# A change to a kernel

A Trainium2 kernel in raw Bass. Each change is traced through the code before it is run; then its result is given, and at the end why.

## The inputs

From the reference program:

~~~python
kernel_name = 'mk_gnn_resnorm_d4_gnn_r8_260f5a'
~~~

The reference program's inputs, by name, type and shape:

~~~text
x: float32 [1250, 512]
src: int32 [21250]
dst: int32 [21250]
edge_attr_4: float32 [21250, 4]
edge_attr_8: float32 [21250, 8]
L0_gnn_W_gat: float32 [512, 512]
L0_gnn_att_src: float32 [8, 64]
L0_gnn_att_dst: float32 [8, 64]
L0_gnn_gat_bias: float32 [512]
L0_gnn_bn_gamma: float32 [512]
L0_gnn_bn_beta: float32 [512]
L0_gnn_W_skip: float32 [512, 512]
L0_gnn_b_skip: float32 [512]
L1_gnn_W_up0: float32 [128, 128]
L1_gnn_W_up1: float32 [128, 128]
L1_gnn_W_mlp1: float32 [8, 64]
L1_gnn_W_mlp2: float32 [64, 64]
L1_gnn_W_mlp3: float32 [64, 64]
L1_gnn_W_mlp4: float32 [64, 512]
L1_gnn_W_out0: float32 [256, 128]
L1_gnn_W_out1: float32 [256, 128]
L2_gnn_W: float32 [512, 512]
L2_gnn_a: float32 [1024, 1]
L2_gnn_base_w: float32 [512, 512]
L2_gnn_spline_w: float32 [512, 512, 8]
L3_gnn_w: float32 [512, 1024]
~~~

## The kernel

This version passes the check below. Parts that the changes do not touch are left out, as marked.

~~~python
import numpy as np
import concourse.bass as bass
from concourse import mybir
from contextlib import ExitStack
N, D, E = 1250, 512, 21250
H, C = 8, 64
MUL, HID = 128, 64
NP, NB = 125, 10
KT = D // 128
EC = E // NP
GT = 4
GS = GT * 128
G = (E + NB * (GS - 1)) // GS
G += G % 2
RW = 16
R_DL, R_SRCF, R_SRCI, R_Y, R_F = 0, 1, 2, 4, 8
# ... lines 17 to 19 left out
SB = 10
ROUNDS = EC // SB
NSPL = 8
STEP = 2.0 / 5
# ... lines 24 to 30 stand in the diff
NT = G * GT
LEAD = 2
assert NB % WR == 0 and G % 4 == 0
HB = NB // 2
assert E + NDB * 127 <= NT * 128 and G % 4 == 0
assert NP * NB == N and NP * EC == E and ROUNDS * SB == EC and ROUNDS % 2 == 1
class Chain:
    def __init__(self, eng, sem):
        self.eng, self.sem, self.n, self.i, self.per, self.at = eng, sem, 0, None, 0, 0
    def link(self, ins):
        ins.then_inc(self.sem, 1)
        self.at += 1
        if self.i is None:
            self.n, self.at = self.n + self.at, 0
            self.eng.wait_ge(self.sem, self.n)
        else:
            self.eng.wait_ge(self.sem, self.i * self.per + (self.n + self.at))
    def trail(self, ins):
        ins.then_inc(self.sem, 1)
        self.at += 1
        self.eng.wait_ge(self.sem, (0 if self.i is None else self.i * self.per) + (self.n + self.at - 1))
    def enter(self, i, per):
        self.i, self.per, self.at = i, per, 0
# ... lines 54 to 56 left out
        self.i, self.at = None, 0
def build(nc, a, out):
    f32, i32, u32 = mybir.dt.float32, mybir.dt.int32, mybir.dt.uint32
    f32r = mybir.dt.float32r
    bf16, f16, u16 = mybir.dt.bfloat16, mybir.dt.float16, mybir.dt.uint16
# ... lines 62 to 65 left out
    with ctx:
        def sb(name, shape, dt=f32):
            return ctx.enter_context(nc.sbuf_tensor(name, shape, dt))
        def dram(name, shape, dt=f32):
            return nc.dram_tensor(name, shape, dt, kind="Internal").ap()
        def sem(name):
            return ctx.enter_context(nc.semaphore(name))
        recs = dram("recs", ((G + 2) * GS, RW))
# ... lines 74 to 79 left out
        x_sb = sb("x_sb", [NP, NB, D])
        cnt_d = sb("cnt_d", [NP, NB * N], u16)
        cnt_s = sb("cnt_s", [NP, NB, N], u16)
# ... lines 83 to 87 left out
        sel_r = sb("sel_r", [128, 2 * H])
        tot_e, base_e = sb("tot_e", [NP, NDB]), sb("base_e", [NP, NDB])
        ngi_e, ngf_e = sb("ngi_e", [128, NDB], i32), sb("ngf_e", [128, NDB])
        gend_e, gbase_e = sb("gend_e", [128, NDB]), sb("gbase_e", [128, NDB])
        ident = sb("ident", [128, 128])
        upper = sb("upper", [128, 128])
        ones = sb("ones", [128, 192])
        iota_src = sb("iota_src", [128, N], f16)
# ... lines 96 to 104 left out
        def at(off, shape, dt=f32):
            size = int(np.prod(shape[1:]))
            words = size if dt in (f32, f32r, i32, u32) else (size + 1) // 2
            assert off + words <= ARENA
            v = arena[:shape[0], off:off + words]
            if dt != f32:
                v = v.bitcast(dt)
            if len(shape) == 3:
                v = v.rearrange("p (a b) -> p a b", a=shape[1])
            if len(shape) == 4:
                v = v.rearrange("p (a b c) -> p a b c", a=shape[1], b=shape[2])
            return v
        PS = ctx.enter_context(nc.psum_tensor("PS", [128, 8, 512], f32))
        o = [0]
        def nxt(shape, dt=f32):
            v = at(o[0], shape, dt)
            o[0] += int(np.prod(shape[1:]))
            return v
        srci, dsti = nxt([NP, EC], i32), nxt([NP, EC], i32)
        dstf, blk, posf = (nxt([NP, EC]) for _ in range(3))
        pos = nxt([NP, EC], u32)
        mask, cum = nxt([NP, NB, EC]), nxt([NP, NB, EC])
        a4, a8, rec = nxt([NP, EC, 4]), nxt([NP, EC, 8]), nxt([NP, EC, RW])
        EMP = 54
        assert (G + 2) * GS % (128 * EMP) == 0
        empty = nxt([128, EMP, RW])
# ... lines 131 to 137 stand in the diff
        w_gat, w_skip = at(18000, [128, KT, D]), at(20048, [128, KT, D])
        att_d = at(22096, [128, KT, 2 * H])
# ... lines 140 to 146 stand in the diff
        cum_e = cnt_d[:, 0:NDB * EC].bitcast(f16).rearrange("p (b e) -> p b e", b=NDB)
        val_e = at(1020, [NP, NDB, EC], u16)
        sc = sb("sc", [NP, NB, 2 * H])
        rows16 = cnt_s[0:2 * H, 0:2, :].rearrange("p a n -> p (a n)").bitcast(f32)
# ... lines 151 to 154 left out
        c2 = sb("c2", [NP, 2, NB])
        sc8 = sb("sc8", [NP, H, NB])
# ... lines 157 to 168 stand in the diff
        cnt_f = at(1020, [NP, 2, N])
        rec_sb = at(9300, [128, G + 2, GT * RW])
# ... lines 171 to 263 left out
        s_empty_ok = sem("s_empty_ok")
# ... lines 265 to 278 left out
        s_h_cp = sem("s_h_cp")
# ... lines 280 to 303 left out
        s_order_cp = sem("s_order_cp")
        s_order_ps = sem("s_order_ps")
# ... lines 306 to 314 left out
        s_recs_clear = sem("s_recs_clear")
        s_rows_cp = sem("s_rows_cp")
        s_rows_out = sem("s_rows_out")
        s_rows_ps = sem("s_rows_ps")
# ... lines 319 to 323 left out
        s_scattered0 = sem("s_scattered0")
        s_scattered1 = sem("s_scattered1")
        s_silu_ok = sem("s_silu_ok")
        s_skip_cp = sem("s_skip_cp")
        s_skip_ps = sem("s_skip_ps")
        s_sort_ok = sem("s_sort_ok")
        s_lane_ok = sem("s_lane_ok")
        s_lane_cp = sem("s_lane_cp")
        s_wt_ps = sem("s_wt_ps")
        s_sp_free = sem("s_sp_free")
# ... lines 334 to 340 stand in the diff
        s_tot_ok = sem("s_tot_ok")
        s_tpw_ps = sem("s_tpw_ps")
# ... lines 343 to 356 left out
        s_w0_in = sem("s_w0_in")
        s_wl2_in = sem("s_wl2_in")
        s_wl3_in = sem("s_wl3_in")
        s_small_in = sem("s_small_in")
        s_r4_cp = sem("s_r4_cp")
        s_wsp_in0 = sem("s_wsp_in0")
        s_wsp_in1 = sem("s_wsp_in1")
        s_x_in = sem("s_x_in")
        s_x_ok = sem("s_x_ok")
        s_xt1_cp = sem("s_xt1_cp")
        s_xt1_ps = sem("s_xt1_ps")
        s_xt2_cp = sem("s_xt2_cp")
        s_xt2_ps = sem("s_xt2_ps")
# ... lines 370 to 386 left out
        def kview(w):
            return w.rearrange("(k p) n -> p k n", p=128)
        def bass_row(v, p):
            return v.rearrange("(a n) -> a n", a=1).to_broadcast([p, v.shape[0]])
        @block.sync
        def _(sp):
            sp.dma_start(dsti, a["dst"].rearrange("(p e) -> p e", p=NP)).then_inc(s_dst_in, 16)
# ... lines 394 to 414 stand in the diff
                sp.dma_start(w_m3[q * HID:(q + 1) * HID, q * HID:(q + 1) * HID], a["L1_gnn_W_mlp3"]).then_inc(s_small_in, 16)
            for q, name in enumerate(("L0_gnn_gat_bias", "L0_gnn_bn_gamma", "L0_gnn_bn_beta")):
                sp.dma_start(bnp[:, q, :], a[name]).then_inc(s_small_in, 16)
# ... lines 418 to 420 left out
            sp.wait_ge(s_scattered0, 16 * SB * (ROUNDS // 2 + 1))
            sp.wait_ge(s_scattered1, 16 * SB * (ROUNDS // 2))
            sp.dma_start(rec_sb[:], recs.rearrange("(g p t) k -> p g (t k)", p=128, t=GT)).then_inc(s_recs_clear, 16)
# ... lines 424 to 438 left out
            for q in range(2):
                sp.dma_start(UV[:, 1, q, :], uv_rows[1 + q * H:2 + q * H, :].to_broadcast([NP, N])).then_inc(s_uv_in1, 16)
# ... lines 441 to 451 left out
            sp.dma_start(w_o0, kview(a["L1_gnn_W_out0"])).then_inc(s_w1_in, 16)
            sp.dma_start(w_o1, kview(a["L1_gnn_W_out1"])).then_inc(s_w1_in, 16)
# ... lines 454 to 474 left out
            for half in range(2):
                sp.wait_ge(s_sp_free, 10 * half + 1)
                sp.dma_start(w_sp[:, 0, :].rearrange("p (k n) -> p k n", k=KT), kview(a["base_wT"])).then_inc(s_wsp_in0, 16)
# ... lines 478 to 486 left out
            sp.dma_start(w_l3, kview(a["w_l3T"])).then_inc(s_wl3_in, 16)
            for b in range(NB):
                sp.wait_ge(s_x_ok, 3 * NB + b + 1)
                sp.dma_start(out[b * NP:(b + 1) * NP, :], x_sb[:, b, :]).then_inc(s_out_done, 16)
            sp.wait_ge(s_out_done, 16 * NB)
        @block.gpsimd
        def _(pool):
# ... lines 494 to 504 left out
            for r in range(4):
                pool.memset(w64[:, r:r + 1], float(64 ** r))
            pool.memset(gidx[:], 0).then_inc(s_const0, 1)
# ... lines 508 to 513 stand in the diff
                               pattern=[[1, 128]], channel_multiplier=-1)
            pool.affine_select(out=ident[:], in_=ident[:], compare_op=ALU.not_equal, fill=1.0, base=0,
                               pattern=[[-1, 128]], channel_multiplier=1).then_inc(s_consts, 1)
            nq = (G + 2) * GS // (128 * EMP)
# ... lines 518 to 541 stand in the diff
                    pool.wait_ge(s_ft_ps, i * 2 + (q + 1))
                    for hf in range(2):
                        ins = pool.tensor_copy(fsl[:, q, :, hf * 8:hf * 8 + 8],
                                               rec_sb[:, bass.ds(i * 4 + (2 * q + hf), 1), :]
                                               .rearrange("p a (t k) -> p (a t) k", k=RW)[:, :, R_F:R_F + 8])
# ... lines 547 to 549 left out
            with pool.Fori(0, H // 2 - 1) as i:
                pool.wait_ge(s_head_free, i * 2 + 4)
                pool.nop(nofuse=True)
                for q in range(2):
                    pool.dma_start(den_rows[bass.ds(i * 2 + q, 1), :], drow[q * C:q * C + 1, :]).then_inc(s_den_io, 16)
                pool.wait_ge(s_den_io, i * 96 + 32)
                pool.nop(nofuse=True)
                pool.dma_start(dcol[:], den_rows[bass.ds(i * 2, 2), :].rearrange("h (p j) -> p h j", p=NP)).then_inc(s_den_io, 16)
                pool.wait_ge(s_rrow_ok, i + 1)
                pool.nop(nofuse=True)
                pool.dma_start(rec_rows[bass.ds(i * 2, 2), :].rearrange("h (p j) -> p h j", p=NP), rcol[:]).then_inc(s_den_io, 16)
# ... lines 561 to 568 left out
            for sl in range(2):
                pool.wait_ge(s_xup_out0 if sl == 0 else s_xup_out1, 16 * NB // 2)
            def slot_of(m):
                return (m % 2) * GT + m // 2
            with pool.Fori(0, G // 4) as i:
                for par in range(2):
# ... lines 575 to 583 left out
                    for m in range(TP):
# ... lines 585 to 587 left out
                        pool.indirect_dma_start(out=ring[:, m, :], out_offset=None, in_=xup,
                                                in_offset=bass.IndirectOffsetOnAxis(gidx[:, par, slot_of(m):slot_of(m) + 1], 0))\
                            .then_inc(s_gath[m], 16)
            pool.wait_ge(s_sp_free, 2 + 2 * (NSPL + 1))
            for k in range(NB):
                pool.tensor_copy(cnt50[:, k, :], cnt_s[:, k, :]).then_inc(s_p3_ok, 1)
        @block.tensor
        def _(pe):
# ... lines 596 to 614 left out
            def uv_transposes(src, nr, done, b0):
                for b in range(NB):
                    ins = t.transpose(PS[:nr, b0 + b // 4, (b % 4) * NP:(b % 4 + 1) * NP], src[:, b, 0:nr], ident[:NP, :NP])
# ... lines 618 to 640 stand in the diff
                    ins = t.transpose(PS[:, 4 + b % 2, k * 128:k * 128 + NP], x_sb[:, b, k * 128:(k + 1) * 128], ident[:NP, :NP])
                ins.then_inc(s_xt_ps, 1)
# ... lines 643 to 648 left out
            def quad_rows(w, xt, q, bank, done):
                n0, n1 = q * 512, min(N, (q + 1) * 512)
                for k in range(KT):
                    ins = t.matmul(PS[32 * k:32 * k + 32, bank, 0:n1 - n0], w[:, k, :], xt[:, k, n0:n1], start=True, stop=True,
                                   tile_position=(0, 32 * k))
                ins.then_inc(done, 1)
            def row_part(q):
                if q == 2:
# ... lines 657 to 663 stand in the diff
                for k in range(KT):
                    ins = t.transpose(PS[:, 2 + c % 2, k * 128:(k + 1) * 128], w_gat[:, k, c * 128:(c + 1) * 128], ident[:])
                ins.then_inc(s_wt_ps, 1)
            def gat_block(b):
                pe.wait_ge(s_xt_cp, b + 1)
# ... lines 669 to 675 stand in the diff
            for m in range(KT):
                for c in range(KT):
# ... lines 678 to 689 stand in the diff
                    quad_rows(wa, xT, 0, 2, s_r4_ps)
                    quad_rows(wa, xT, 1, 3, s_r4_ps)
                if j == ROUNDS - 3:
                    pe.wait_ge(s_r4_cp, 1)
                    quad_rows(wa, xT, 2, 2, s_r4_ps)
                if j == ROUNDS - 2:
                    pe.wait_ge(s_r4_cp, 3)
                    row_part(0)
# ... lines 698 to 704 stand in the diff
                    ins = t.matmul(PS[0:1, 7, w * (G // 2):(w + 1) * (G // 2)], w64[:, r:r + 1], ind[:, :, 4 * (r % 2) + 2 * w + r // 2],
# ... lines 706 to 708 left out
            pe.wait_ge(s_order_cp, 4)
            def count_groups(g0, pairs):
                with pe.Fori(0, pairs) as i:
                    for par in range(2):
                        pe.wait_ge(s_oh_ok, i * 2 + (g0 + par + 1))
                        pe.wait_ge(s_oha_ok, i * 2 + (g0 + par + 1))
                        pe.wait_ge(s_cnt_left, i * 2 + (g0 + par + 1))
                        for k in range(GT):
                            for q in range(3):
                                n0, n1 = q * 512, min(N, (q + 1) * 512)
                                ins = t.matmul(PS[:NP, 3 * par + q, 0:n1 - n0], oh_dst[:, par * GT + k, 0:NP],
                                               oh_src[:, par * GT + k, n0:n1], start=(k == 0), stop=(k == GT - 1))
                        ins.then_inc(s_cnt_ps, 1)
            def skip_block(b):
                if b >= 2:
                    pe.wait_ge(s_skip_cp, b - 1)
                else:
                    pe.wait_ge(s_h_cp, NB)
                t.matmul(PS[:NP, 6 + b % 2, :], ones[:, 0:NP], b_rows, start=True, stop=False)
# ... lines 728 to 748 stand in the diff
                if b >= 2:
                    pe.wait_ge(s_cnts_cp, b - 1)
                for j in range(NB):
                    ins = t.transpose(PS[:NP, 3 * (b % 2) + j // 4, (j % 4) * NP:(j % 4 + 1) * NP],
# ... lines 753 to 759 stand in the diff
                    for k in range(GT):
# ... lines 761 to 811 left out
            with pe.Fori(0, H // 2) as i:
                for par in range(2):
                    pe.wait_ge(s_hs_ok, i * 2 + (par + 1))
                    pe.wait_ge(s_head_free, i * 2 + (par + 1))
                    for sblk in range(NB):
                        pe.wait_ge(s_p_ok, i * (2 * NB) + (par * NB + sblk + 1))
                        for q in range(3):
                            n0, n1 = q * 512, min(N, (q + 1) * 512)
# ... lines 820 to 864 left out
            def scat(m, n):
# ... lines 866 to 868 left out
                s, bank = m % 4, out_bank[m % 4]
# ... lines 870 to 902 left out
            def msg_transposes(b):
                for h in range(2):
                    if b >= 2:
                        pe.wait_ge(s_mt_cp, 2 * (b - 2) + h + 1)
                    for k in range(4):
                        c0 = (4 * b + k) * 256 + h * 128
# ... lines 909 to 933 left out
            for q in range(3):
                n0, n1 = q * 512, min(N, (q + 1) * 512)
# ... lines 936 to 946 left out
            def agg_part(w, b0, k):
                for q in range(3):
                    n0, n1 = q * 512, min(N, (q + 1) * 512)
# ... lines 950 to 965 left out
            for q in range(3):
                n0, n1 = q * 512, min(N, (q + 1) * 512)
# ... lines 968 to 980 left out
            for half in range(2):
                if half:
                    pe.wait_ge(s_y2_cp, HB)
# ... lines 984 to 1024 left out
                                   start=(k == 0), stop=(k == NB - 1))
                ins.then_inc(s_y3_ps, 1)
# ... lines 1027 to 1032 stand in the diff
            def evac_T(dst, done, copied, banks, layer=0, then=None):
                if layer:
                    ln_sqrt(layer, 0)
                for b in range(NB):
# ... lines 1037 to 1039 left out
                    A(dst[:, :, b * NP:(b + 1) * NP],
                      PS[:, banks[b % 2], :].rearrange("p (k n) -> p k n", k=KT)[:, :, 0:NP], ACT.Copy).then_inc(copied, 1)
# ... lines 1042 to 1045 left out
            def evac_uv(dst, nr, b0, ok, done):
                act.wait_ge(done, 1)
                for q in range(3):
                    n0, n1 = q * 4 * NP, min(N, (q + 1) * 4 * NP)
                    ins = A(dst[:, n0:n1], PS[:nr, b0 + q, 0:n1 - n0], ACT.Copy)
                ins.then_inc(ok, 1)
            def scale_lanes(j):
                act.wait_ge(s_lane_ok, j + 1)
# ... lines 1054 to 1063 stand in the diff
                A(h_sb[:, b, :], PS[:NP, 6 + b % 2, :], ACT.Copy).then_inc(s_h_cp, 1)
            def w_transposed(c):
                act.wait_ge(s_wt_ps, c + 1)
                A(wgT[:, c, :], PS[:, 2 + c % 2, :], ACT.Copy).then_inc(s_wa_cp, 1)
            for b in range(NB):
# ... lines 1069 to 1091 stand in the diff
                if j == ROUNDS - 2:
                    quad_out(2, 2)
                if j == ROUNDS - 1:
# ... lines 1095 to 1097 left out
            act.wait_ge(s_order_cp, 4)
            def last_onehot(par, g, n, n3):
# ... lines 1100 to 1103 left out
                A(nslot[:, par:par + 1], pslot[:, par, 2 * GT - 1:2 * GT], ACT.Copy, scale=-1.0).then_inc(s_nslot_ok, 1)
# ... lines 1105 to 1107 left out
                A(oh_dst[:, par * GT + GT - 1, 0:NP], ohtmp[:], ACT.Relu, scale=-1.0, bias=1.0).then_inc(s_oha_ok, 1)
                act.wait_ge(s_oha_ok, n)
            def counts_out(par, n):
# ... lines 1111 to 1113 left out
                A(cnt_ev[:, par, :], psv, ACT.Copy).then_inc(s_cnt_left, 1)
            last_onehot(0, 0, 1, 0)
            last_onehot(1, 1, 2, 2)
            def count_groups(g0, pairs):
                with act.Fori(0, pairs) as i:
# ... lines 1119 to 1135 stand in the diff
            for b in range(NB):
                act.wait_ge(s_cntt_ps, b + 1)
                for q in range(3):
                    j0, j1 = 4 * q, min(NB, 4 * q + 4)
                    ins = A(cnt_s[:, j0:j1, b * NP:(b + 1) * NP],
                            PS[:NP, 3 * (b % 2) + q, 0:(j1 - j0) * NP].rearrange("p (j n) -> p j n", n=NP), ACT.Copy)
# ... lines 1142 to 1144 left out
            def feat_in(n):
                for q in range(2):
                    act.wait_ge(s_ft_ps, n + (q + 3))
                    A(fT[:, q, :], PS[:16, 6 + q, :], ACT.Copy).then_inc(s_ft_cp, 1)
            def edge_silu(n, n3, n8, ahead):
                for l in range(3):
                    if l == 2 and ahead:
                        feat_in(n + 2)
                    for q in range(2):
# ... lines 1154 to 1156 left out
                        A(hid[:, q, l, :], PS[:, 4 + q, :], ACT.Silu, scale=sc0 if l == 0 else sc1).then_inc(s_hid_ok, 1)
# ... lines 1158 to 1169 left out
            A(a2[:].rearrange("p q t -> p (q t)"), PS[:, 6, 0:2 * KT], ACT.Copy).then_inc(s_wa_cp, 1)
            for c in range(KT):
                act.wait_ge(s_wt_ps, KT + c + 3)
                A(w2T[:, c, :], PS[:, 2 + c % 2, :], ACT.Copy).then_inc(s_wa_cp, 1)
            act.wait_ge(s_wt_ps, 2 * KT + 3)
            A(wa2[:, :, 0:2], PS[:, 2, 0:KT * 2].rearrange("p (k n) -> p k n", k=KT), ACT.Copy).then_inc(s_wa_cp, 1)
            def rows_in(dst, n):
                for q in range(2):
                    for c in range(3):
                        n0, n1 = c * 4 * NP, min(N, (c + 1) * 4 * NP)
# ... lines 1180 to 1201 left out
            def next_features(h, par):
                act.wait_ge(s_pv_done, h * NB + WR)
                c0 = (1 - par) * 2 * C
# ... lines 1205 to 1238 left out
            def scaled_onehots(m, par, n, n4):
# ... lines 1240 to 1243 left out
                for y in range(4):
                    ins = A(sel4[:, s, y * DB:(y + 1) * DB], eq4[:, m // 4, s * DB:(s + 1) * DB], ACT.Copy,
                            scale=gslot[:, par, c + R_Y + y:c + R_Y + y + 1])
# ... lines 1247 to 1270 left out
            for q in range(3):
                n0, n1 = q * 512, min(N, (q + 1) * 512)
                act.wait_ge(s_r4_ps, 4 + q)
                A(rows4b[:, n0:n1], PS[:, q, 0:n1 - n0], ACT.Copy).then_inc(s_r4_cp, 1)
            for q in range(3):
                n0, n1 = q * 512, min(N, (q + 1) * 512)
# ... lines 1277 to 1305 left out
            def z_out(b):
                act.wait_ge(s_z_ps, b + 1)
                A(z_sb[:, b, :], PS[:NP, 5 + b % 2, :], ACT.Copy).then_inc(s_z_cp, 1)
# ... lines 1309 to 1312 left out
        def _(dve):
# ... lines 1314 to 1316 left out
            v.memset(empty, 0.0).then_inc(s_empty_ok, 1)
            dve.wait_ge(s_empty_ok, 1)
            v.memset(empty[:, :, 0:1], -1.0).then_inc(s_empty_ok, 1)
# ... lines 1320 to 1331 left out
            v.tensor_copy(tot, cum[:, :, EC - 1]).then_inc(s_tot_ok, 1)
# ... lines 1333 to 1343 left out
            v.tensor_scalar(dl1, dl1, 1.0, None, ALU.add)
            for b in range(NDB):
                ins = v.tensor_scalar(mask_e[:, b, :], blk_e, float(b), None, ALU.is_equal)
            link(ins)
            link(v.tensor_tensor_scan(cum_e.rearrange("p b e -> p (b e)"), mask_e.rearrange("p b e -> p (b e)"),
                                      mask_e.rearrange("p b e -> p (b e)"), 0.0, ALU.add, ALU.max))
# ... lines 1350 to 1362 stand in the diff
                ins = v.scalar_tensor_tensor(cum[:, b, :], cum[:, b, :], base[:, b:b + 1], mask[:, b, :], ALU.add, ALU.mult)
            link(ins)
            link(v.tensor_reduce(posf, cum.rearrange("p b e -> p e b"), X, ALU.add))
            link(v.tensor_copy(pos, posf))
# ... lines 1367 to 1382 stand in the diff
            link(ins)
            m = NDB
# ... lines 1385 to 1390 left out
            link(v.tensor_scalar(dl_i, pos.bitcast(i32), 7, 3, ALU.arith_shift_right, ALU.bitwise_and))
            v.tensor_tensor(blk_i, blk_i, dl_i, ALU.add)
            link(v.tensor_scalar(pos.bitcast(i32), pos.bitcast(i32), -GS, None, ALU.bitwise_and))
            v.tensor_tensor(pos.bitcast(i32), pos.bitcast(i32), blk_i, ALU.add).then_inc(s_rec_ok, 1)
            dve.wait_ge(s_rec_ok, 1)
            v.tensor_reduce(sel_r[:], ident[:].rearrange("p (k r) -> p r k", k=KT)[:, 0:2 * H, :], X, ALU.add)
# ... lines 1397 to 1414 stand in the diff
                    dve.wait_ge(s_gc_ps, 1)
                    v.tensor_copy(gcol[:], PS[:NDB, 3, 0:1]).then_inc(s_gc_cp, 1)
            dve.wait_ge(s_gc_cp, 1)
            v.tensor_scalar(ind[:].rearrange("p i m -> p (i m)"), iota_src[:NDB, 0:NT], gcol[:, 0:1], None, ALU.is_ge).then_inc(s_ind_ok, 1)
# ... lines 1419 to 1433 left out
            dve.wait_ge(s_order_ps, ROUNDS + 2)
            v.tensor_copy(srt[:, 0, :], PS[:, 0, 0:NT]).then_inc(s_order_cp, 1)
            v.tensor_scalar(srt[:, 1, :], PS[:, 1, 0:NT], -1.0, None, ALU.add).then_inc(s_order_cp, 1)
            dve.wait_ge(s_order_cp, 4)
# ... lines 1438 to 1533 left out
            def normalise(i):
                o_i = OT[:, bass.ds(i, 1), :].rearrange("p a n -> p (a n)")
                v.tensor_tensor(o_i, o_i, rrow, ALU.mult).then_inc(s_norm_ok, 1)
            def dve_head(h, i, par, last=False, rec=None):
                for sblk in range(NB):
# ... lines 1539 to 1549 left out
                    if sblk == NB - 1 and rec is not None:
                        dve.wait_ge(s_den_io, rec * 96 + 96)
# ... lines 1552 to 1569 left out
            self_loops(ALU.subtract)
            recip_rows(H // 2 - 1)
# ... lines 1572 to 1578 stand in the diff
            ins.then_inc(s_var_ok, 1)
            dve.wait_ge(s_bnsd_ok, 1)
            link(v.reciprocal(scl1[:], scl1[:]))
            link(v.tensor_tensor(scl1[:], scl1[:], bnp[:, 1, :], ALU.mult))
# ... lines 1583 to 1589 left out
            def layernorm(layer, add, had=0):
                n0 = (layer - 1) * NB
                for b in range(NB + 1):
# ... lines 1593 to 1595 left out
                    if b >= 1:
                        dve.wait_ge(s_ln_sd, n0 + b)
                        link(v.reciprocal(rstd[:, b - 1:b], rstd[:, b - 1:b]))
                        v.tensor_scalar(x_sb[:, b - 1, :], x_sb[:, b - 1, :], mv[:, b - 1, 0:1], rstd[:, b - 1:b],
                                        ALU.subtract, ALU.mult).then_inc(s_x_ok, 1)
                dve.wait_ge(s_x_ok, n0 + NB)
            def add1(b):
                dve.wait_ge(s_o_ps, b + 1)
                v.tensor_tensor(x_sb[:, b, :], x_sb[:, b, :], PS[:NP, 6 + b % 2, :], ALU.add).then_inc(s_o_cp, 1)
# ... lines 1605 to 1770 left out
~~~

## The check

Each version is built for the chip and then run in the instruction-level simulator with its race detector on. The run must end, and the outputs must be finite and agree with the reference within bounds. A version can fail by a data race, a semaphore race, a deadlock, NaN or inf, wrong values, a read of memory that it has not written, or a refusal by the build. The simulator fills memory that was never written with NaN and refuses most reads of bytes that still belong to an earlier tile.

## Change 1, to the kernel above

~~~diff
--- before.py
+++ after.py
@@ -24,7 +24,6 @@
 KAPPA = (1.0 / 6.0) ** (1.0 / 3.0)
 SILU2 = 1.679177
 WR = 5
-ACT_SRC = 4
 DB = 32
 NDB = -(-N // DB)
 TP = 2 * GT
@@ -131,7 +130,6 @@
         tot, base = nxt([NP, NB]), nxt([NP, NB])
         ngi, ngf, gend, gbase = nxt([128, NB], i32), nxt([128, NB]), nxt([128, NB]), nxt([128, NB])
         gi, gf, gbf = nxt([1, G + 2], i32), nxt([1, G + 2]), nxt([1, G + 2])
-        stage_rec, stage_pos = nxt([NP, 2, SB, RW]), nxt([NP, 2, SB], u32)
         assert o[0] <= 12000
         b_rows = at(12000, [128, D])
         xT = at(13000, [128, KT, N])
@@ -140,7 +138,7 @@
         wgT = at(26000, [128, KT, D])
         h_sb = at(23120, [NP, NB, D])
         wa = sb("wa", [128, KT, 32])
-        rows4 = at(26200, [128, N])
+        rows4 = cnt_s[:, 2:4, :].rearrange("p a n -> p (a n)").bitcast(f32)
         blk_i, dl_i = at(12520, [NP, EC], i32), at(12790, [NP, EC], i32)
         blk_e = at(12700, [NP, EC], f16)
         mask_e = cnt_s[:].rearrange("p b n -> p (b n)")[:, 0:NDB * EC].rearrange("p (b e) -> p b e", b=NDB)
@@ -157,12 +155,14 @@
         sc2 = sb("sc2", [NP, H, NB])
         rden = sb("rden", [NP, NB])
         tile_i, lane_i = dsti, blk.bitcast(i32)
-        tile_f, lane_f = dstf, posf
+        tile_f, lane_f = dstf.bitcast(f16)[:, 0:EC], posf.bitcast(f16)[:, 0:EC]
+        src_f = dstf.bitcast(f16)[:, EC:2 * EC]
+        PR = SB // 2
         dl1 = at(5800, [NP, EC])
-        lane_oh = at(10620, [NP, 2 * SB, 128], f16)
-        lane_src = at(1020, [NP, 2 * SB, 128], f16)
-        lane_dl = at(2300, [NP, 2 * SB, 128], f16)
-        tile_oh = at(3580, [NP, 2 * SB, NT], f16)
+        iota2 = sb("iota2", [NP, 2 * NT], f16)
+        lane_oh, lane_src, lane_dl = (at(off, [NP, 2 * PR, 2 * 128], f16).rearrange("p a (c t) -> p a c t", t=2)
+                                      for off in (10620, 1020, 2300))
+        tile_oh = at(3580, [NP, 2 * PR, 2 * NT], f16).rearrange("p a (c t) -> p a c t", t=2)
         srt = sb("srt", [128, 2, NT])
         oh_src = at(1020, [128, 2 * GT, N], bf16)
         oh_dst = at(11000, [128, 2 * GT, NP + 1], bf16)
@@ -334,7 +334,6 @@
         s_sq2_ok = sem("s_sq2_ok")
         s_st_ok = sem("s_st_ok")
         s_st_ps = sem("s_st_ps")
-        s_staged = sem("s_staged")
         s_sv_ok = sem("s_sv_ok")
         s_t2_ok = sem("s_t2_ok")
         s_t_ok = sem("s_t_ok")
@@ -394,21 +393,19 @@
             sp.dma_start(srci, a["src"].rearrange("(p e) -> p e", p=NP)).then_inc(s_rec_in, 16)
             sp.dma_start(a4, a["edge_attr_4"].rearrange("(p e) k -> p e k", p=NP)).then_inc(s_rec_in, 16)
             sp.dma_start(a8, a["edge_attr_8"].rearrange("(p e) k -> p e k", p=NP)).then_inc(s_rec_in, 16)
-            sp.wait_ge(s_empty_ok, 2)
-            flat = recs.rearrange("(q p e) k -> q p (e k)", p=128, e=EMP)
-            nq = (G + 2) * GS // (128 * EMP)
-            for q in range(nq):
-                sp.dma_start(flat[q], empty.rearrange("p e k -> p (e k)")).then_inc(s_recs_clear, 16)
-            sp.dma_start(x_sb[:], a["x"].rearrange("(b p) n -> p b n", p=NP)).then_inc(s_x_in, 16)
-            sp.dma_start(w_gat, kview(a["L0_gnn_W_gat"])).then_inc(s_w0_in, 16)
-            sp.dma_start(w_skip, kview(a["L0_gnn_W_skip"])).then_inc(s_w0_in, 16)
             sp.wait_ge(s_wdiag_zero, 1)
             for q, name in enumerate(("L0_gnn_att_src", "L0_gnn_att_dst")):
                 for h in range(H):
                     p0 = (h % 2) * C
                     sp.dma_start(att_d[p0:p0 + C, h // 2, q * H + h:q * H + h + 1], a[name][h:h + 1, :].rearrange("h c -> c h"))\
                       .then_inc(s_w0_in, 16)
-            sp.dma_start(b_rows[0:1, :], a["L0_gnn_b_skip"].rearrange("(a n) -> a n", a=1)).then_inc(s_w0_in, 16)
+            sp.wait_ge(s_empty_ok, 2)
+            flat = recs.rearrange("(q p e) k -> q p (e k)", p=128, e=EMP)
+            nq = (G + 2) * GS // (128 * EMP)
+            for q in range(nq):
+                sp.dma_start(flat[q], empty.rearrange("p e k -> p (e k)")).then_inc(s_recs_clear, 16)
+            sp.dma_start(w_skip, kview(a["L0_gnn_W_skip"])).then_inc(s_small_in, 16)
+            sp.dma_start(b_rows[0:1, :], a["L0_gnn_b_skip"].rearrange("(a n) -> a n", a=1)).then_inc(s_small_in, 16)
             for q in range(2):
                 sp.dma_start(w_m1[q * 8:q * 8 + 8, q * HID:(q + 1) * HID], a["L1_gnn_W_mlp1"]).then_inc(s_small_in, 16)
                 sp.dma_start(w_m2[q * HID:(q + 1) * HID, q * HID:(q + 1) * HID], a["L1_gnn_W_mlp2"]).then_inc(s_small_in, 16)
@@ -508,6 +505,8 @@
             pool.iota(gi, pattern=[[1, G + 2]], base=0, channel_multiplier=0)
             pool.iota(iota_src[:], pattern=[[1, N]], base=0, channel_multiplier=0, allow_small_or_imprecise_dtypes=True)
             pool.iota(iota_dst[:], pattern=[[1, NP]], base=0, channel_multiplier=0, allow_small_or_imprecise_dtypes=True)
+            pool.iota(iota2[:].rearrange("p (c t) -> p c t", t=2), pattern=[[1, NT], [0, 2]], base=0, channel_multiplier=0,
+                      allow_small_or_imprecise_dtypes=True)
             pool.iota(cen[:], pattern=[[1, NSPL]], base=0, channel_multiplier=0, allow_small_or_imprecise_dtypes=True)
             pool.wait_ge(s_const0, 1)
             pool.affine_select(out=upper[:], in_=upper[:], compare_op=ALU.is_gt, fill=0.0, base=0,
@@ -518,24 +517,13 @@
             pool.wait_ge(s_recs_clear, 16 * nq)
             pool.wait_ge(s_rec_ok, 1)
             pool.memset(cnt_d[:], 0).then_inc(s_const0, 1)
-            def scatter_round(j, sl, n_staged, n_out):
-                sent = s_scattered0 if sl == 0 else s_scattered1
-                if n_out is not None:
-                    pool.wait_ge(sent, n_out)
+            for c in range(EC):
+                j, sent = c // SB, s_scattered0 if (c // SB) % 2 == 0 else s_scattered1
+                if c % SB == 0 and j >= 2:
+                    pool.wait_ge(sent, 16 * SB * (j // 2))
                     pool.nop(nofuse=True)
-                pool.tensor_copy(stage_pos[:, sl, :], pos[:, bass.ds(j * SB, SB)])
-                pool.tensor_copy(stage_rec[:, sl, :, :], rec[:, bass.ds(j * SB, SB), :]).then_inc(s_staged, 1)
-                pool.wait_ge(s_staged, n_staged)
-                pool.nop(nofuse=True)
-                for k in range(SB):
-                    pool.indirect_dma_start(out=recs, out_offset=bass.IndirectOffsetOnAxis(stage_pos[:, sl, k:k + 1], 0),
-                                            in_=stage_rec[:, sl, k, :], in_offset=None).then_inc(sent, 16)
-            scatter_round(0, 0, 1, None)
-            scatter_round(1, 1, 2, None)
-            scatter_round(2, 0, 3, 16 * SB)
-            with pool.Fori(0, (ROUNDS - 3) // 2) as j:
-                scatter_round(j * 2 + 3, 1, j * 2 + 4, j * (16 * SB) + 16 * SB)
-                scatter_round(j * 2 + 4, 0, j * 2 + 5, j * (16 * SB) + 2 * 16 * SB)
+                pool.indirect_dma_start(out=recs, out_offset=bass.IndirectOffsetOnAxis(pos[:, c:c + 1], 0),
+                                        in_=rec[:, c, :], in_offset=None).then_inc(sent, 16)
             pool.wait_ge(s_recs_clear, 16 * (nq + 1))
             with pool.Fori(0, G // 4) as i:
                 for q in range(2):
@@ -618,23 +606,23 @@
                 ins.then_inc(done, 1)
             pe.wait_ge(s_consts, 1)
             pe.wait_ge(s_tot_ok, 1)
-            t.matmul(PS[:NP, 7, 0:NB], upper[:NP, :NP], tot, start=True, stop=True)
-            t.matmul(PS[:, 7, 16:16 + NB], ones[:NP, 0:128], tot, start=True, stop=True).then_inc(s_order_ps, 1)
+            t.matmul(PS[:NP, 0, 0:NB], upper[:NP, :NP], tot, start=True, stop=True)
+            t.matmul(PS[:, 0, 16:16 + NB], ones[:NP, 0:128], tot, start=True, stop=True).then_inc(s_order_ps, 1)
             pe.wait_ge(s_tot_ok, 2)
-            t.matmul(PS[:NP, 6, 0:NDB], upper[:NP, :NP], tot_e[:], start=True, stop=True)
-            t.matmul(PS[:, 6, 64:64 + NDB], ones[:NP, 0:128], tot_e[:], start=True, stop=True).then_inc(s_order_ps, 1)
+            t.matmul(PS[:NP, 1, 0:NDB], upper[:NP, :NP], tot_e[:], start=True, stop=True)
+            t.matmul(PS[:, 1, 64:64 + NDB], ones[:NP, 0:128], tot_e[:], start=True, stop=True).then_inc(s_order_ps, 1)
             def sort_batch(j):
                 pe.wait_ge(s_sort_ok, j + 1)
                 pe.wait_ge(s_lane_cp, j + 1)
                 for n in range(SB):
-                    r = (j % 2) * SB + n
+                    r, e = (j % 2) * PR + n // 2, n % 2
                     for q, lane in enumerate((lane_src, lane_dl)):
-                        ins = t.matmul(PS[:, q, 0:NT], lane[:, r, :], tile_oh[:, r, :],
+                        ins = t.matmul(PS[:, q, 0:NT], lane[:, r, :, e], tile_oh[:, r, :, e],
                                        start=(j == 0 and n == 0), stop=(j == ROUNDS - 1 and n == SB - 1))
                 ins.then_inc(s_order_ps, 1)
             def x_block(b):
-                if b == 0:
-                    pe.wait_ge(s_x_in, 16)
+                if b % HB == 0:
+                    pe.wait_ge(s_x_in, 16 * (b // HB + 1))
                 if b >= 2:
                     pe.wait_ge(s_xt_cp, b - 1)
                 for k in range(KT):
@@ -657,7 +645,7 @@
                     pe.wait_ge(s_r4_cp, 2)
                 pe.wait_ge(s_r4_cp, q + 1)
                 n0, n1 = q * 512, min(N, (q + 1) * 512)
-                t.matmul(PS[:2 * H, 2 + q % 2, 0:n1 - n0], sel_r[:], rows4[:, n0:n1], start=True, stop=True).then_inc(s_rows_ps, 1)
+                t.matmul(PS[:2 * H, 2 + q % 2, 0:n1 - n0], sel_r[:NP], rows4[:, n0:n1], start=True, stop=True).then_inc(s_rows_ps, 1)
             def w_transposed(c):
                 if c >= 2:
                     pe.wait_ge(s_wa_cp, c - 1)
@@ -669,7 +657,9 @@
                 node_block(b, w_gat, s_h_ps, s_h_cp)
             for b in range(NB):
                 x_block(b)
-            pe.wait_ge(s_w0_in, 16 * (3 + 2 * H))
+            pe.wait_ge(s_w0_in, 16 * (1 + 2 * H))
+            for b in range(HB):
+                gat_block(b)
             for c in range(KT):
                 w_transposed(c)
             pe.wait_ge(s_wa_cp, KT)
@@ -678,12 +668,14 @@
                     ins = t.matmul(PS[:, 2, m * 2 * H:(m + 1) * 2 * H], wgT[:, c, m * 128:(m + 1) * 128], att_d[:, c, :],
                                    start=(c == 0), stop=(c == KT - 1))
             ins.then_inc(s_wt_ps, 1)
+            for b in range(HB, NB - 2):
+                gat_block(b)
             pe.wait_ge(s_order_cp, 2)
             t.matmul(PS[:NDB, 3, 0:1], gbase_e[0:1, :], ones[0:1, 0:1], start=True, stop=True).then_inc(s_gc_ps, 1)
             for j in range(ROUNDS):
                 sort_batch(j)
-                if j % 3 == 0 and j // 3 < HB:
-                    gat_block(j // 3)
+                if j in (3, 8):
+                    gat_block(NB - 2 + j // 8)
                 if j == ROUNDS - 4:
                     pe.wait_ge(s_wa_cp, KT + 1)
                     pe.wait_ge(s_gc_cp, 1)
@@ -698,7 +690,7 @@
                     row_part(1)
             pe.wait_ge(s_rows_cp, 1)
             row_part(2)
-            pe.wait_ge(s_h_cp, HB)
+            pe.wait_ge(s_h_cp, NB)
             pe.wait_ge(s_ind_ok, 1)
             for w in range(2):
                 for r in range(4):
@@ -728,21 +720,19 @@
                 for k in range(KT):
                     ins = t.matmul(PS[:NP, 6 + b % 2, :], xT[:, k, b * NP:(b + 1) * NP], w_skip[:, k, :], start=False, stop=(k == KT - 1))
                 ins.then_inc(s_skip_ps, 1)
-            for b in range(NB + HB):
+            for b in range(NB + 1):
                 count_groups(2 * b, 1)
                 if b == 0:
                     for c in range(NB):
-                        ins = t.matmul(PS[:NP, 6, c * 2 * H:(c + 1) * 2 * H], rows4[:, c * NP:(c + 1) * NP], sel_r[:],
+                        ins = t.matmul(PS[:NP, 6, c * 2 * H:(c + 1) * 2 * H], rows4[:, c * NP:(c + 1) * NP], sel_r[:NP],
                                        start=True, stop=True)
                     ins.then_inc(s_cols_ps, 1)
                     pe.wait_ge(s_gc_cp, 2)
                 if b == 1:
                     pe.wait_ge(s_cols_cp, 1)
-                if b < HB:
-                    gat_block(HB + b)
-                else:
-                    skip_block(b - HB)
-            count_groups(2 * (NB + HB), G // 2 - NB - HB)
+                if b >= 1:
+                    skip_block(b - 1)
+            count_groups(2 * (NB + 1), G // 2 - NB - 1)
             pe.wait_ge(s_cnt_flushed, G + 2)
             for b in range(NB):
                 pe.wait_ge(s_cntf_ok, b + 1)
@@ -753,7 +743,7 @@
                                       cnt_f[:, b % 2, j * NP:(j + 1) * NP], ident[:NP, :NP])
                 ins.then_inc(s_cntt_ps, 1)
             pe.wait_ge(s_cnts_cp, NB)
-            pe.wait_ge(s_small_in, 16 * 9)
+            pe.wait_ge(s_small_in, 16 * 11)
             def feat_transposes(n):
                 for q in range(2):
                     pe.wait_ge(s_fs_ok, n + (q + 1))
@@ -1027,6 +1017,10 @@
         @block.scalar
         def _(act):
             A = nc.scalar.activation
+            x_in = a["x"].rearrange("(b p) n -> p b n", p=NP)
+            for q in range(2):
+                act.dma_start(x_sb[:, q * HB:(q + 1) * HB, :], x_in[:, q * HB:(q + 1) * HB, :]).then_inc(s_x_in, 16)
+            act.dma_start(w_gat, kview(a["L0_gnn_W_gat"])).then_inc(s_w0_in, 16)
             def ln_sqrt(layer, b):
                 act.wait_ge(s_ln_var, (layer - 1) * NB + b + 1)
                 A(rstd[:, b:b + 1], mv[:, b, 1:2], ACT.Sqrt, bias=epsc[:NP, :]).then_inc(s_ln_sd, 1)
@@ -1054,10 +1048,8 @@
                 if j >= 2:
                     act.wait_ge(s_order_ps, j + 1)
                 for n in range(SB):
-                    r, c = (j % 2) * SB + n, j * SB + n
-                    ins = A(lane_dl[:, r, :], lane_oh[:, r, :], ACT.Copy, scale=dl1[:, c:c + 1])
-                    if n >= SB - ACT_SRC:
-                        ins = A(lane_src[:, r, :], lane_oh[:, r, :], ACT.Copy, scale=rec[:, c, R_SRCF:R_SRCF + 1])
+                    r, e, c = (j % 2) * PR + n // 2, n % 2, j * SB + n
+                    ins = A(lane_dl[:, r, :, e], lane_oh[:, r, :, e], ACT.Copy, scale=dl1[:, c:c + 1])
                 ins.then_inc(s_lane_cp, 1)
             def gat_out(b):
                 act.wait_ge(s_h_ps, b + 1)
@@ -1069,23 +1061,27 @@
                 act.wait_ge(s_xt_ps, b + 1)
                 A(xT[:, :, b * NP:(b + 1) * NP],
                   PS[:, 4 + b % 2, :].rearrange("p (k n) -> p k n", k=KT)[:, :, 0:NP], ACT.Copy).then_inc(s_xt_cp, 1)
+            for b in range(HB):
+                gat_out(b)
             for c in range(KT):
                 w_transposed(c)
             act.wait_ge(s_wt_ps, KT + 1)
             act.wait_ge(s_const0, 1)
             A(wa[:, :, 0:2 * H], PS[:, 2, 0:KT * 2 * H].rearrange("p (k n) -> p k n", k=KT), ACT.Copy).then_inc(s_wa_cp, 1)
+            for b in range(HB, NB - 2):
+                gat_out(b)
             def quad_out(q, bank):
                 n0, n1 = q * 512, min(N, (q + 1) * 512)
                 act.wait_ge(s_r4_ps, q + 1)
-                A(rows4[:, n0:n1], PS[:, bank, 0:n1 - n0], ACT.Copy).then_inc(s_r4_cp, 1)
+                A(rows4[:, n0:n1], PS[:NP, bank, 0:n1 - n0], ACT.Copy).then_inc(s_r4_cp, 1)
             def rows_out(q):
                 n0, n1 = q * 512, min(N, (q + 1) * 512)
                 act.wait_ge(s_rows_ps, q + 1)
                 A(rows16[:, n0:n1], PS[:2 * H, 2 + q % 2, 0:n1 - n0], ACT.Copy).then_inc(s_rows_cp, 1)
             for j in range(ROUNDS):
                 scale_lanes(j)
-                if j % 3 == 1 and j // 3 < HB:
-                    gat_out(j // 3)
+                if j in (4, 9):
+                    gat_out(NB - 2 + j // 9)
                 if j == ROUNDS - 3:
                     quad_out(0, 2)
                     quad_out(1, 3)
@@ -1119,17 +1115,15 @@
                     for par in range(2):
                         counts_out(par, i * 2 + (g0 + par + 1))
                         last_onehot(par, i * 2 + (g0 + par + 2), i * 2 + (g0 + par + 3), i * 4 + (2 * (g0 + par) + 4))
-            for b in range(NB + HB):
+            for b in range(NB + 1):
                 count_groups(2 * b, 1)
                 if b == 0:
                     act.wait_ge(s_cols_ps, 1)
                     A(sc[:].rearrange("p b n -> p (b n)"), PS[:NP, 6, 0:NB * 2 * H], ACT.Copy).then_inc(s_cols_cp, 1)
-                if b < HB:
-                    gat_out(HB + b)
                 else:
-                    act.wait_ge(s_skip_ps, b - HB + 1)
-                    A(x_sb[:, b - HB, :], PS[:NP, 6 + (b - HB) % 2, :], ACT.Copy).then_inc(s_skip_cp, 1)
-            count_groups(2 * (NB + HB), G // 2 - 1 - NB - HB)
+                    act.wait_ge(s_skip_ps, b)
+                    A(x_sb[:, b - 1, :], PS[:NP, 6 + (b - 1) % 2, :], ACT.Copy).then_inc(s_skip_cp, 1)
+            count_groups(2 * (NB + 1), G // 2 - 2 - NB)
             counts_out(0, G - 1)
             counts_out(1, G)
             act.wait_ge(s_rows_out, 16)
@@ -1350,13 +1344,13 @@
             v.tensor_copy(tot_e[:, 0:1], cum_e[:, 0, EC - 1:EC])
             v.tensor_tensor(tot_e[:, 1:NDB], cum_e[:, 1:NDB, EC - 1], cum_e[:, 0:NDB - 1, EC - 1], ALU.subtract).then_inc(s_tot_ok, 1)
             dve.wait_ge(s_order_ps, 1)
-            link(v.tensor_scalar(ngi, PS[:, 7, 16:16 + NB], float(GS - 1), None, ALU.add))
+            link(v.tensor_scalar(ngi, PS[:, 0, 16:16 + NB], float(GS - 1), None, ALU.add))
             link(v.tensor_scalar(ngi, ngi, GS.bit_length() - 1, None, ALU.arith_shift_right))
             link(v.tensor_copy(ngf, ngi))
             link(v.tensor_tensor_scan(gend, ones[:, :NB], ngf, 0.0, ALU.mult, ALU.add))
             link(v.tensor_tensor(gbase, gend, ngf, ALU.subtract))
             link(v.tensor_scalar(ngf, gbase, float(GS), -1.0, ALU.mult, ALU.add))
-            ins = v.tensor_tensor(base, PS[:NP, 7, 0:NB], ngf[:NP], ALU.add)
+            ins = v.tensor_tensor(base, PS[:NP, 0, 0:NB], ngf[:NP], ALU.add)
             ins.then_inc(s_order_cp, 1)
             dve.wait_ge(s_order_cp, 1)
             for b in range(NB):
@@ -1367,16 +1361,17 @@
             link(v.tensor_scalar(tile_i, pos.bitcast(i32), 7, None, ALU.arith_shift_right))
             link(v.tensor_scalar(lane_i, pos.bitcast(i32), 127, None, ALU.bitwise_and))
             v.tensor_copy(tile_f, tile_i)
+            v.tensor_copy(src_f, srci)
             v.tensor_copy(lane_f, lane_i)
             dve.wait_ge(s_order_ps, 2)
-            link(v.tensor_scalar(ngi_e[:], PS[:, 6, 64:64 + NDB], 127.0, None, ALU.add))
+            link(v.tensor_scalar(ngi_e[:], PS[:, 1, 64:64 + NDB], 127.0, None, ALU.add))
             link(v.tensor_scalar(ngi_e[:], ngi_e[:], 7, None, ALU.arith_shift_right))
             link(v.tensor_copy(ngf_e[:], ngi_e[:]))
             link(v.tensor_tensor_scan(gend_e[:], ones[:, :NDB], ngf_e[:], 0.0, ALU.mult, ALU.add))
             link(v.tensor_tensor(gbase_e[:], gend_e[:], ngf_e[:], ALU.subtract))
             link(v.tensor_scalar(ngf_e[:], gbase_e[:], 128.0, -1.0, ALU.mult, ALU.add))
             link(v.tensor_tensor(ngf_e[:NP, 1:NDB], ngf_e[:NP, 1:NDB], cum_e[:, 0:NDB - 1, EC - 1], ALU.subtract))
-            v.tensor_tensor(base_e[:], PS[:NP, 6, 0:NDB], ngf_e[:NP], ALU.add).then_inc(s_order_cp, 1)
+            v.tensor_tensor(base_e[:], PS[:NP, 1, 0:NDB], ngf_e[:NP], ALU.add).then_inc(s_order_cp, 1)
             dve.wait_ge(s_order_cp, 2)
             for b in range(NDB):
                 ins = v.scalar_tensor_tensor(val_e[:, b, :], cum_e[:, b, :], base_e[:, b:b + 1], mask_e[:, b, :], ALU.add, ALU.mult)
@@ -1397,18 +1392,18 @@
             for j in range(ROUNDS):
                 if j >= 2:
                     dve.wait_ge(s_order_ps, j + 1)
-                r0, c0 = (j % 2) * SB, j * SB
-                for n in range(SB):
-                    ins = v.tensor_scalar(lane_oh[:, r0 + n, :], iota_src[:NP, 0:128], lane_f[:, c0 + n:c0 + n + 1], None, ALU.is_equal)
-                ins.then_inc(s_lane_ok, 1)
-                for n in range(SB):
-                    v.tensor_scalar(tile_oh[:, r0 + n, :], iota_src[:NP, 0:NT], tile_f[:, c0 + n:c0 + n + 1], None, ALU.is_equal)
+                rs = slice((j % 2) * PR, (j % 2 + 1) * PR)
+                def of_pairs(vals, width):
+                    return vals[:, j * SB:(j + 1) * SB].rearrange("p (a t) -> p a t", t=2).unsqueeze(2)\
+                        .to_broadcast([NP, PR, width, 2])
+                def numbers(width):
+                    return iota2[:, 0:2 * width].rearrange("p (c t) -> p c t", t=2).unsqueeze(1).to_broadcast([NP, PR, width, 2])
+                v.tensor_tensor(lane_oh[:, rs], numbers(128), of_pairs(lane_f, 128), ALU.is_equal).then_inc(s_lane_ok, 1)
+                v.tensor_tensor(tile_oh[:, rs], numbers(NT), of_pairs(tile_f, NT), ALU.is_equal)
                 dve.wait_ge(s_lane_ok, j + 1)
-                for n in range(SB - ACT_SRC):
-                    ins = v.tensor_scalar(lane_src[:, r0 + n, :], lane_oh[:, r0 + n, :], rec[:, c0 + n, R_SRCF:R_SRCF + 1], None, ALU.mult)
-                ins.then_inc(s_sort_ok, 1)
+                v.tensor_tensor(lane_src[:, rs], lane_oh[:, rs], of_pairs(src_f, 128), ALU.mult).then_inc(s_sort_ok, 1)
                 if j == 10:
-                    dve.wait_ge(s_w0_in, 16 * (3 + 2 * H))
+                    dve.wait_ge(s_small_in, 16 * 11)
                     for k in range(KT):
                         d = w_skip[:, k, k * 128:(k + 1) * 128]
                         v.tensor_tensor(d, d, ident[:], ALU.add)
@@ -1572,7 +1567,7 @@
             dve.wait_ge(s_head_free, H + 3)
             normalise(H // 2 - 1)
             dve.wait_ge(s_norm_ok, H // 2 + 1)
-            dve.wait_ge(s_small_in, 16 * 9)
+            dve.wait_ge(s_small_in, 16 * 11)
             link(bn_part(KT - 1))
             for k in range(KT):
                 ins = v.bn_aggr(mv1[:, k, :], bst1[:, k, :, :].rearrange("p q n -> p (q n)"))
~~~

### Trace

1. Hunk by hunk, no judgement.
 - Constants: `ACT_SRC` goes.
 - Arena: `stage_rec` and `stage_pos` go; `rows4` moves from arena word 26200 to `cnt_s[:, 2:4, :]`, now 125 partitions.
 - Sort operands: `tile_f`, `lane_f`, `src_f` become f16 halves of `dstf`/`posf`; `iota2` is new; `lane_oh`, `lane_src`, `lane_dl`, `tile_oh` become paired views.
 - Semaphores: `s_staged` goes.
 - SP: the att loads move ahead of the record clears; `w_skip` and `b_rows` move to `s_small_in`; the x and `w_gat` loads leave SP.
 - Pool: `iota2` is filled; scatters read `pos` and `rec` directly, unrolled over 170 columns.
 - PE: prefix sums move from banks 7/6 to 0/1; `x_block` waits at b=0 and b=5; the gat blocks move earlier; the count loop has 11 trips; waits change to 16*17 and 16*11.
 - ACT: issues x in two halves on `s_x_in`, and `w_gat` on `s_w0_in`; gat_out calls move.
 - DVE: banks 0/1, f16 copies, paired `tensor_tensor` one-hots, and `s_small_in` waits.

2. Arena sizes. `nxt` gives srci 0, dsti 170, dstf 340, blk 510, posf 680, pos 850, mask 1020, cum 2720, a4 4420, a8 5100, rec 6460 to 9180, empty to 10044, and the last buffer ends at 10266. `lane_oh` is 10*256 f16 = 1280 words, 10620 to 11900. `lane_src` 1020 to 2300, `lane_dl` to 3580 and `tile_oh` 4160/2 = 2080 words to 5660 keep their old footprint. `dl1` at 5800 is clear of them.

3. Does `h_sb` run into `wgT` now that blocks 5 to 9 are written early? `h_sb` block b starts at 23120+512b; block 4 ends at 25680, below `wgT` at 26000. Block 5 covers 25680 to 26192 and overlaps it. On ACT, `gat_out(5)` comes after `act.wait_ge(s_wt_ps, KT + 1)`, which PE increments on the last matmul reading `wgT`. That wait orders the overwrite.

4. `rows4` in `cnt_s`: `mask_e` uses the first 6800 u16 and `rows4` uses 2500 to 5000. `mask_e` is last read for `val_e`, before round 0; ACT writes `rows4` at round 14, behind `s_lane_ok`. `rows16` is at elements 0 to 2500, disjoint. Dropped partitions 125 to 127 have p%32 = 29 to 31, while `sel_r` selects only remainders 0 to 15, so `sel_r[:NP]` loses nothing. Later `cnt_s` writes follow `s_cols_ps` and `s_rows_out`.

5. Direct scatter. Round 2 waits `s_scattered0` >= 160, with only round 0's ten increments of 16 issued on it; round 3 does the same on the other semaphore; round 16 waits 1280 after eight even rounds. SP's waits are 1440 and 1280, matching nine and eight rounds. `pos` is final at `s_rec_ok`, for which Pool waits. No printed line writes `pos` or `rec` afterwards.

6. Banks. The prefix writes 0 and 1. Sort batch 0 also writes 0/1, but waits `s_sort_ok` 1, which DVE raises after its prefix reads. Gat blocks use 6/7, now free of the prefix. `PS[0:1, 7, ...]` follows `pe.wait_ge(s_h_cp, NB)`. `node_block`'s own waits are left out.

7. Gat order. PE runs 0 to 4, transposes, 5 to 7, then j=3 gives block 8 and j=8 gives block 9. ACT runs 0 to 4, transposes, 5 to 7, then j=4 gives 8 and j=9 gives 9. At j=4 ACT needs `s_order_ps` 5, that is batch 2, already reachable; then `s_h_ps` 9 follows batch 3. No cycle.

8. Are `w_skip` and `b_rows` landed when `skip_block(0)` reads them? PE waits `s_small_in` 16*11 only after the counts. DVE however waits the full 176 at j=10 (2 + 6 + 3 loads), and PE's `sort_batch(11)` waits `s_sort_ok` 12, raised after that. The order goes through DVE and holds.

9. `s_w0_in`: one `w_gat` plus 16 att loads = 17, and the wait asks for the full 272. No partial wait is printed on that semaphore.

10. `s_x_in`. ACT issues, back to back and with no wait between:
`act.dma_start(x_sb[:, q * HB:(q + 1) * HB, :], ...).then_inc(s_x_in, 16)` for q=0 and q=1. PE waits `pe.wait_ge(s_x_in, 16 * (b // HB + 1))`: 16 at b=0, 32 at b=5.
Can 16 be reached without half 0? The Trainium skill's DMA page says a DMA's 16 is a sum of separate engine completions, and that two in-flight DMAs on one semaphore can satisfy an early threshold with the later one's increments. It also says that an HWDGE copy on k engines posts 16-k at once. Here the slowest dim is 125, so k = 5 if the access patterns are carried as written: each DMA posts 11 immediately, making 22 >= 16 with no data landed.
Whatever k is, the count of 16 may mix both halves' increments. PE reads `x_sb[:, 0, ...]` in `x_block(0)` on that wait alone. The earlier `s_consts` and `s_tot_ok` waits do not observe x. Only the total of 32 at b=5 is sound. The old single DMA had 16 as its full count.

11. Does anything else order half 0 before PE? ACT issues the DMAs but waits on none of them; SP no longer touches x. The printed code has no second semaphore for the halves, though elsewhere it uses pairs such as `s_wsp_in0`/`s_wsp_in1`. The suspicion stands.

12. DVE operands. `lane_oh[:, rs]`, `numbers` and `of_pairs` have three free dims, which fits the `tensor_tensor` layout of three 3-D patterns. f16 holds 127, 207 and 1249 exactly. `tile_f` and `src_f` are disjoint halves of `dstf`. The matmul operands `lane[:, r, :, e]` have step 2, within one partition. The DVE waits for srci and for `iota2` are in left-out lines.

13. Counts. PE covers 22 groups and then 15 pairs = 52; ACT covers 22, then 14 pairs = 50, then two closing `counts_out`. Skip blocks 0 to 9 match on both sides.

14. Weighing. The only open fault is the partial wait on `s_x_in`, shared by two concurrent DMAs; it exists on every schedule as an ambiguous wait, and stale or unwritten x would be its consequence. It is met at `x_block(0)`, early in the run. The forecast is a semaphore race report, with a data race on `x_sb` as the next reading.

Verdict before the run: it fails with a semaphore race (chance of passing: 6 in 100).

### Result

The version failed with a semaphore race.

~~~text
SemaphoreRace: PE (I-1144) waits for semaphore $226 s_x_in >= 16, which can be met by Activation (I-4171) (incremented it to 16) and also by Activation (I-4172) (incremented it to 32): on hardware the wait may pass after either.
~~~

## Trying a fix

Step 10 found this fault. PE I-1144 is the wait for 16 in `x_block(0)`; Activation I-4171 and I-4172 are the q=0 and q=1 loads that share `s_x_in` ($226), taking it to 16 and 32. Each half needs its own semaphore; waiting for 32 first would undo the split.

~~~diff
--- before.py
+++ after.py
@@ -362,4 +362,5 @@
         s_wsp_in1 = sem("s_wsp_in1")
         s_x_in = sem("s_x_in")
+        s_x_in1 = sem("s_x_in1")
         s_x_ok = sem("s_x_ok")
         s_xt1_cp = sem("s_xt1_cp")
@@ -623,5 +624,5 @@
             def x_block(b):
                 if b % HB == 0:
-                    pe.wait_ge(s_x_in, 16 * (b // HB + 1))
+                    pe.wait_ge(s_x_in if b == 0 else s_x_in1, 16)
                 if b >= 2:
                     pe.wait_ge(s_xt_cp, b - 1)
@@ -1020,5 +1021,6 @@
             x_in = a["x"].rearrange("(b p) n -> p b n", p=NP)
             for q in range(2):
-                act.dma_start(x_sb[:, q * HB:(q + 1) * HB, :], x_in[:, q * HB:(q + 1) * HB, :]).then_inc(s_x_in, 16)
+                act.dma_start(x_sb[:, q * HB:(q + 1) * HB, :], x_in[:, q * HB:(q + 1) * HB, :])\
+                    .then_inc(s_x_in if q == 0 else s_x_in1, 16)
             act.dma_start(w_gat, kview(a["L0_gnn_W_gat"])).then_inc(s_w0_in, 16)
             def ln_sqrt(layer, b):
~~~

Each semaphore now has one load behind it, so its 16 is the full count of that half, and blocks 0 and 5 each wait for their own. The change removed `s_staged`, so one added semaphore keeps the old number. The waits of 272 and 176 are full totals. What remains is a second fault hidden by the early stop, likely in the paired operands or the moved `rows4`, whose guards partly stand in left-out lines. Chance of passing: 82 in 100.

The patched version passed the check.

The pass confirms that the shared count was the fault and that the check finds no second fault behind it; the patched version was not run on a chip. The patch cures: each wait now needs the whole of one load. It gives up nothing of the change: both loads still go out back to back. A wait for 32 at b=0 would also cure, but would hold block 0 for half 1. The forecast's hidden second fault, partly a guess at left-out lines, did not appear.

## Why change 1 failed

The rule that decides the case is from the Trainium skill's DMA page: two DMAs in flight on one semaphore cannot be told apart by a partial count. The kernel before the change had one x load, so 16 was its full count.

A chip would be exposed too. If the 125 partitions set the split, the early increments of step 10 pass the first wait, and `x_block(0)` could transpose x that has not arrived. PE's earlier waits, such as `s_tot_ok`, may hide this by timing but do not order it.

The trace in hindsight. The forecast was right, and step 10 decided it. Its figures recount: 125 gives k = 5, 16-5 = 11, and twice 11 is 22; its "if the access patterns are carried as written" marks that as conditional.

The figures of steps 2, 5, 8, 9 and 13 also recount: the arena end of 10266, the waits of 1440 and 1280, 11 `s_small_in` loads, 17 `s_w0_in` loads and 52 groups.

Steps 6 and 12 leave `node_block`'s waits and DVE's waits for srci and `iota2` to unseen lines. The patched version keeps those parts of the change, so the check accepts them, the paired `tensor_tensor` operands included. The `x_sb` data race of step 14 would be a consequence of the same wait, not a second fault; the message does not report one.

To carry over. When one load is split into several DMAs on the same semaphore, compare every wait with the total of all that may be in flight: a wait below that total identifies no particular DMA, so the reader of the first piece must wait for that total, or the piece must have a semaphore of its own, or the later loads must be ordered after that reader's wait or after the first load's completion.
